# A change to a kernel

A Trainium2 kernel in raw Bass. Each change is traced through the code before it is run; then its result is given, and at the end why.

## The inputs

From the reference program:

~~~python
kernel_name = 'mk_gnn_ffn_d1_gnn_r32_7d39a7'
_drawn_inputs = setup_inputs
def setup_inputs(seed: int=0):
    np.random.seed(seed)
    _w = jnp.asarray
    def _rec_inputs():
        import jax
        import jax.numpy as jnp
        _gk = jax.random.key(seed)
        x = -0.0002117 + 1 * jax.random.normal(jax.random.fold_in(_gk, 1), (3125, 256), jnp.float32)
        src = jax.random.randint(jax.random.fold_in(_gk, 2), (50000,), 0, 3125, jnp.int32)
        dst = jax.random.randint(jax.random.fold_in(_gk, 3), (50000,), 0, 3125, jnp.int32)
        _o = jnp.argsort(dst, stable=True)
        src = src[_o]
        dst = dst[_o]
        return (x, src, dst)
    x, src, dst = _rec_inputs()
    def _L0_gnn_setup():
        import jax, jax.numpy as jnp
        import numpy as np
        N_NODES = 3125
        N_EDGES = 100000
        D = 256
        key = jax.random.key(seed)
        ks = jax.random.split(key, 6)
        x = jax.random.normal(ks[0], (N_NODES, D), dtype=jnp.float32)
        edge_src = jax.random.randint(ks[1], (N_EDGES,), 0, N_NODES, dtype=jnp.int32)
        edge_dst = jax.random.randint(ks[2], (N_EDGES,), 0, N_NODES, dtype=jnp.int32)
        w = jnp.ones((1,), dtype=jnp.float32) * 3.0
        W1 = jax.random.normal(ks[3], (64, D), dtype=jnp.float32) * 0.05
        W2 = jax.random.normal(ks[4], (32, 64), dtype=jnp.float32) * 0.1
        W3 = jax.random.normal(ks[5], (D, 32), dtype=jnp.float32) * 0.1
        return {'x': x, 'edge_src': edge_src, 'edge_dst': edge_dst, 'w': w, 'W1': W1, 'W2': W2, 'W3': W3}
    _L0_gnn_all = _L0_gnn_setup()
    _L0_gnn_in = {k: v for k, v in _L0_gnn_all.items() if k in ('w', 'W1', 'W2', 'W3')}
    del _L0_gnn_all
    def _L0_ffn_setup():
        import jax, jax.numpy as jnp
        import numpy as np
        TOP_K = 2
        key = jax.random.key(seed)
        ks = jax.random.split(key, 4)
        B, L, D, H, E = (8, 128, 256, 1024, 8)
        s = 0.02
        return {'x': jax.random.normal(ks[0], (B, L, D), jnp.float32), 'Wg': jax.random.normal(ks[1], (D, E), jnp.float32) * s, 'bg': jnp.zeros((E,), jnp.float32), 'W1': jax.random.normal(ks[2], (E, D, H), jnp.float32) * s, 'b1': jnp.zeros((E, H), jnp.float32), 'W2': jax.random.normal(ks[3], (E, H, D), jnp.float32) * s, 'b2': jnp.zeros((E, D), jnp.float32)}
    _L0_ffn_all = _L0_ffn_setup()
    _L0_ffn_in = {k: v for k, v in _L0_ffn_all.items() if k in ('Wg', 'bg', 'W1', 'b1', 'W2', 'b2')}
    del _L0_ffn_all
    return {'x': x, 'src': src, 'dst': dst, 'L0_gnn_w': _L0_gnn_in['w'], 'L0_gnn_W1': _L0_gnn_in['W1'], 'L0_gnn_W2': _L0_gnn_in['W2'], 'L0_gnn_W3': _L0_gnn_in['W3'], 'L0_ffn_Wg': _L0_ffn_in['Wg'], 'L0_ffn_bg': _L0_ffn_in['bg'], 'L0_ffn_W1': _L0_ffn_in['W1'], 'L0_ffn_b1': _L0_ffn_in['b1'], 'L0_ffn_W2': _L0_ffn_in['W2'], 'L0_ffn_b2': _L0_ffn_in['b2']}
def setup_inputs(seed=0):
    import zlib
    import numpy as np
    out = dict(_drawn_inputs(seed))
    spreads = {'L0_ffn_bg': (0.0, 0.328), 'L0_ffn_b1': (0.0, 0.633), 'L0_ffn_b2': (0.0, 0.1)}
    factors = {}
    for name, (base, spread) in spreads.items():
        noise = np.random.default_rng([zlib.crc32(name.encode()), seed]).standard_normal(out[name].shape)
        drawn = base * np.exp(spread * noise) if base else spread * noise
        out[name] = jnp.asarray(drawn.astype(out[name].dtype))
    for name, factor in factors.items():
        out[name] = (out[name] * factor).astype(out[name].dtype)
    return out
~~~

## The kernel

This version passes the check below. Parts that the changes do not touch are left out, as marked.

~~~python
import math
from contextlib import ExitStack
import concourse.bass as bass
from concourse import mybir
P = 128
NODES, D, EDGES = 3125, 256, 50000
F1, F2 = 64, 32
EXPERTS, HID, TOPK = 8, 1024, 2
TILES = -(-NODES // P)
ROWS = TILES * P
TAIL = NODES - (TILES - 1) * P
# ... lines 12 to 24 stand in the diff
GAP_RING = 4
# ... lines 26 to 32 stand in the diff
CHUNK = 1024
CHUNKS = 2 * EXPERTS * D * HID // (P * CHUNK)
HALF = CHUNK // 2
# ... lines 36 to 38 left out
Z_SCALE, X_SCALE, W_SCALE, H_SCALE = 2.0**5, 2.0**11, 2.0**8, 2.0**4
PADDED_POSITION = 65536.0
def gnn_moe(nc, x, src, dst, w, w1gT, w2gT, w3gT, wg, bg, weights, b1, b2, out):
    fp32, fp16, i32 = mybir.dt.float32, mybir.dt.float16, mybir.dt.int32
    ALU, ACT, AX = mybir.AluOpType, mybir.ActivationFunctionType, mybir.AxisListType
    z_table = nc.dram_tensor("z_table", (ROWS, P), fp16).ap()
    x_table = nc.dram_tensor("x_table", (ROWS + P, 2 * D), fp16).ap()
    ctx = ExitStack()
    with ctx:
        def sb(name, shape, dt=fp32):
            return ctx.enter_context(nc.sbuf_tensor(name, shape, dt))
        def sem(name):
            return ctx.enter_context(nc.semaphore(name))
        w_hi = sb("w_hi", [P, CHUNKS * 1024], fp16)
        w_lo = sb("w_lo", [P, CHUNKS * 1024], fp16)
        shared = sb("shared", [P, EXPERTS * HID])
        z_ring = shared[:, 0:Z_SLOTS * P // 2].bitcast(fp16)
        hot = shared[:, Z_SLOTS * P // 2:(Z_SLOTS + HOT_RING) * P // 2].bitcast(fp16).rearrange(
# ... lines 57 to 77 stand in the diff
            return spare[:, a:a + n]
        def sort_tiles(cols):
            blocks, pairs = TILES, cols + TILES - 1
            at = dict(
                is_block=sort_part(blocks * cols // 2).bitcast(fp16),
                running=sort_part(blocks * cols // 2 + 1).bitcast(fp16),
                low=sort_part(PERM_RING * P // 2).bitcast(fp16).rearrange("p (r n) -> p r n", r=PERM_RING),
                high=sort_part(PERM_RING * (cols + pairs) // 2).bitcast(fp16).rearrange("p (r n) -> p r n", r=PERM_RING),
                gap=sort_part(GAP_RING * pairs // 2).bitcast(fp16).rearrange("p (r n) -> p r n", r=GAP_RING),
                past=sort_part(pairs // 2).bitcast(fp16))
            for name in ("block_i", "place_i", "tile_i"):
                at[name] = sort_part(cols).bitcast(i32)
            for name in ("block", "base", "in_block", "to", "low_f", "tile_f", "less_pair"):
                at[name] = sort_part(cols)
# ... lines 92 to 101 stand in the diff
        xn2T = [a.rearrange("p (j d) -> p j d", j=GROUP)
                for a in (shared[:, TILES * D:(TILES + GROUP) * D],
# ... lines 104 to 111 stand in the diff
        w3_parts = sb("w3_parts", [3 * F2, D], fp16)
        wgate = sb("wgate", [P, 2, EXPERTS])
        bg_rep = sb("bg_rep", [P, EXPERTS])
        w_rep = sb("w_rep", [P, 1])
        ident = sb("ident", [P, P])
        ident16 = sb("ident16", [P, P], fp16)
        w_ident = sb("w_ident", [P, P])
        fold = sb("fold", [P, F1])
        zero16 = sb("zero16", [P, P], fp16)
# ... lines 121 to 131 left out
        rstd = sb("rstd", [P, TILES])
        nmr = sb("nmr", [P, TILES])
# ... lines 134 to 158 left out
        SLOT_COLS = 5
# ... lines 160 to 172 left out
        before = rows_flat[:, P:2 * P]
# ... lines 174 to 183 left out
        h_hi, h_lo, hT_hi, hT_lo = halves[0:2], halves[2:4], halves[4:6], halves[6:8]
        x_rows = [xs_flat[:, 4 * HID:4 * HID + D].bitcast(fp16), z_flat[:, HID + D:HID + 2 * D].bitcast(fp16)]
        assert 4 * HID + D <= TILES * D - EXPERTS * D
# ... lines 187 to 192 stand in the diff
        ps_ends = ps[0:TILES, 7 * BANK + 260:7 * BANK + 261]
        ps_path = ps[0:1, 7 * BANK + 264:7 * BANK + 264 + P]
        ps_idle = ps[:, 6 * BANK:7 * BANK]
        ps_u = ps[0:F1, 0:GROUP * P]
# ... lines 197 to 199 left out
        ps_count = ps[:, 0:2 * TE]
        ps_slot = ps[:, BANK:BANK + 2 * SLOT_TILES]
        ps_hid = ps[:, 0:HID]
# ... lines 203 to 212 stand in the diff
            "h_lo_ok y_ps y_a_ok y_ok y_scattered "
        ).split()}
        held = {e.engine: sem(f"held{n}") for n, e in enumerate((nc.gpsimd, nc.vector))}
        z_in = [sem(f"z_in{j}") for j in range(Z_SEMS)]
# ... lines 217 to 220 left out
        x_in = [sem(f"x_in{g}") for g in range(GROUPS)]
        x1_stored = [sem(f"x1_stored{g}") for g in range(GROUPS)]
        table_z = z_table.rearrange("(i p) c -> p i c", p=P)
        table_x = x_table.rearrange("(i p) c -> p i c", p=P)
# ... lines 225 to 233 stand in the diff
            return ap.rearrange("p (o k) -> p o k", o=1).broadcast_to([P, n, ap.shape[1]])
        def bcast_in(ap, n):
            return ap.rearrange("p (k o) -> p k o", o=1).broadcast_to([P, ap.shape[1], n])
        def peeled(eng, n):
            yield 0
            with eng.Fori(1, n) as i:
                yield i
        def freed(eng, name, n):
            if not (isinstance(n, int) and n <= 0):
                eng.wait_ge(S[name], n)
        def hold(eng):
            eng.sem_inc(held[eng.engine], 1)
# ... lines 246 to 251 stand in the diff
            for g in range(GROUPS):
                tiles = slice(g * GROUP, min((g + 1) * GROUP, full))
                sp.dma_start(xs[:, tiles, :], x[tiles.start * P:tiles.stop * P, :].rearrange(
# ... lines 255 to 261 stand in the diff
            sp.dma_start(wgate[:, :, :], wg.rearrange("(c p) e -> p c e", p=P)).then_inc(S["params_in"], 16)
            sp.dma_start(bg_rep[:, :], bg.rearrange("(o e) -> o e", o=1).broadcast_to([P, EXPERTS])).then_inc(S["params_in"], 16)
            sp.dma_start(w_rep[:, :], w.rearrange("(o e) -> o e", o=1).broadcast_to([P, 1])).then_inc(S["params_in"], 16)
            with sp.Fori(0, GROUPS) as g:
                sp.wait_ge(S["z_lo"], g + 1)
                sp.dma_start(table_z[:, bass.ds(g * GROUP, GROUP), :],
                             z_tab[:, bass.ds(g * GROUP, GROUP), :]).then_inc(S["z_stored"], 16)
            for s in range(2):
                sp.dma_start(stage[:, s, :], wflat[0, :, s * HALF:(s + 1) * HALF]).then_inc(w_in[s], 16)
# ... lines 271 to 281 left out
            for g in range(GROUPS):
                group = slice(g * GROUP, (g + 1) * GROUP)
# ... lines 284 to 303 left out
        def _(pool):
# ... lines 305 to 323 left out
            pool.wait_ge(S["const_chain"], 15)
            select(fold[:, :], ALU.not_equal, 1.0, -F1, [[-1, F1]], 1)
            imprecise = dict(allow_small_or_imprecise_dtypes=True)
            for ap, pattern, base, mult in (
# ... lines 328 to 333 stand in the diff
                (row_iota[:, :], [[0, TOPK], [P, TILES]], 1, 1),
# ... lines 335 to 358 stand in the diff
            pool.iota(lo_iota, pattern=[[1, P]], base=0, channel_multiplier=0, **imprecise).then_inc(S["const2"], 1)
            pool.wait_ge(S["const2"], 2)
            pool.affine_select(out=before, in_=before, compare_op=ALU.is_gt, fill=0.0, base=0,
                               pattern=[[1, P]], channel_multiplier=-1).then_inc(S["const2"], 1)
            pool.sem_inc(S["values_ok"], 4)
            with pool.Fori(0, TOPK * TILES // (2 * SLOT_COLS)) as i:
                for s in range(2):
                    cols = bass.ds(i * (2 * SLOT_COLS) + s * SLOT_COLS, SLOT_COLS)
# ... lines 367 to 374 left out
            def gather(t):
                if t > 1:
                    pool.wait_ge(S["tok_ps"], t - 1)
                pool.indirect_dma_start(
                    out=x_rows[t % 2], out_offset=None, in_=x_table,
                    in_offset=bass.IndirectOffsetOnAxis(ap=slot_row[:, t:t + 1], axis=0)).then_inc(tok_in[t % 2], 16)
            def scatter(t):
# ... lines 382 to 384 left out
                pool.indirect_dma_start(
                    out=out, out_offset=bass.IndirectOffsetOnAxis(ap=slot_row[:, t:t + 1], axis=0),
                    in_=y_b, in_offset=None, compute_op=ALU.add).then_inc(S["y_scattered"], 16)
# ... lines 388 to 393 left out
        @block.vector
        def _(dve):
            dve.memset(xs[:, full:TILES, :], 0.0).then_inc(S["zeros"], 1)
# ... lines 397 to 402 stand in the diff
                    dve.bn_stats(bn[:, i, :], xs[:, i, :]).then_inc(S[n_stats], 1)
                dve.wait_ge(S[n_stats], (g + 1) * GROUP)
                for i in range(g * GROUP, (g + 1) * GROUP):
                    dve.bn_aggr(mv[:, i, :], bn[:, i, :]).then_inc(S[n_aggr], 1)
            def scales(batches, b, n_std, n_rstd, n_nmr):
                part = batches[b]
                dve.wait_ge(S[n_std], b + 1)
                dve.reciprocal(rstd[:, part], std[:, part]).then_inc(S[n_rstd], 1)
                dve.wait_ge(S[n_rstd], b + 1)
# ... lines 412 to 423 stand in the diff
            def z_halves(g):
# ... lines 425 to 432 stand in the diff
                                  ALU.subtract).then_inc(S["z_lo"], 1)
            chained = [0]
            def sort_step(ins):
# ... lines 436 to 438 left out
            def rank(c):
                at, cols, pairs = sorts[c], COLS[c], PAIRS[c]
# ... lines 441 to 474 left out
                dve.scalar_tensor_tensor(at["less_pair"], at["tile_f"], -1.0, at["block"],
                                         ALU.mult, ALU.subtract).then_inc(S["ranked"], 1)
                dve.wait_ge(S["lanes_ok"], 2 * c + 1)
                dve.wait_ge(S["paths_ps"], c + 1)
                if c > 1:
                    dve.wait_ge(S["pair_done"], FIRST_PAIR[c - 1])
                path = ps_path[:, 0:pairs]
                dve.tensor_scalar(paths[:, 0, c % 2, 0:pairs], path, float(P), None, ALU.mult).then_inc(S["paths_ok"], 1)
                dve.scalar_tensor_tensor(paths[:, 1, c % 2, 0:pairs], path, float(-P), iota128[0:1, 0:pairs],
                                         ALU.mult, ALU.add).then_inc(S["paths_ok"], 1)
            def permute(c, j):
                at, cols = sorts[c], COLS[c]
                n, slot, one = FIRST_TILE[c] + j, j % PERM_RING, slice(j, j + 1)
                if j >= PERM_RING:
                    dve.wait_ge(S["perm_done"], n + 1 - PERM_RING)
                high = at["high"][:, slot]
                dve.tensor_scalar(at["low"][:, slot], iota0[:, :], at["low_f"][:, one], None, ALU.is_equal)
                dve.tensor_scalar(high[:, 0:cols], iota1[:, 0:cols], at["tile_f"][:, one], at["to"][:, one],
                                  ALU.is_equal, ALU.mult).then_inc(S["perm_in"], 1)
            def sorted_out(c):
                cols, n = COLS[c], FIRST_TILE[c]
                dve.wait_ge(S["perm_done"], n + cols)
                dve.tensor_scalar(dst_i[:, n:n + cols], ps_perm[:, 0:cols], float(CENTER), None,
                                  ALU.add).then_inc(S["sorted_ok"], 1)
                dve.tensor_copy(lanes[:, FIRST_PAIR[c]:FIRST_PAIR[c + 1]],
                                ps_perm[:, cols:cols + PAIRS[c]]).then_inc(S["lanes_ok"], 1)
            def one_hot(c, i):
                n = FIRST_PAIR[c] + i
                if n >= HOT_RING:
# ... lines 504 to 548 stand in the diff
                dve.wait_ge(S["lanes_ok"], 2 * c + 2)
                for i in range(PAIRS[c]):
                    if c + 1 < SORTS:
                        for j in share(i, PAIRS[c], COLS[c + 1], AHEAD):
                            permute(c + 1, j)
# ... lines 554 to 562 stand in the diff
            def low_h2(g):
                low = slice(F2, 2 * F2)
                dve.wait_ge(S["h2_hi"], g + 1)
                dve.scalar_tensor_tensor(hid2T[low, :], ps_h2[low, :], 0.0, hid2T[low, :],
                                         ALU.max, ALU.subtract).then_inc(S["h2_ok"], 1)
            def x1_rows(g):
                rows = xs[:, g * GROUP:(g + 1) * GROUP, :].rearrange("p j d -> p (j d)")
                dve.wait_ge(S["h3_sb_ok"], g + 1)
                dve.tensor_tensor(rows, h3_sb[g % 2], rows, ALU.add).then_inc(S["x1_ok"], 1)
                dve.wait_ge(S["x1_ok"], g + 1)
                stats(g, ("stats2", "aggr2"))
            def x_low(g):
                group = slice(g * GROUP, (g + 1) * GROUP)
# ... lines 576 to 706 left out
            tile(TURNS - 1, 0)
            tile(TURNS - 1, 1, last=True)
            add_b2(SLOT_TILES - 2)
# ... lines 710 to 715 stand in the diff
            def load_table(function):
                act.activation(unread[:, :], eps_t[:, :], function).then_inc(S["table_loaded"], 1)
            def deviations(part, n_aggr, n_std):
# ... lines 719 to 725 stand in the diff
                for j in range(GROUP):
                    act.wait_ge(S[n_ps], GROUP * g + (j + 1))
# ... lines 728 to 735 stand in the diff
                    act.wait_ge(S["ranked"], c + 1)
                if j >= GAP_RING:
                    act.wait_ge(S["pair_in"], FIRST_TILE[c] + j + 1 - GAP_RING)
                act.activation(at["gap"][:, j % GAP_RING], iota1[:, 0:PAIRS[c]], ACT.Abs,
                               bias=at["less_pair"][:, j:j + 1]).then_inc(S["gap_ok"], 1)
            def pair_hot(c, j):
                at, n = sorts[c], FIRST_TILE[c] + j
                if j + 1 < COLS[c]:
                    gap(c, j + 1)
                act.wait_ge(S["gap_ok"], n + 1)
                if j >= PERM_RING:
                    act.wait_ge(S["perm_done"], n + 1 - PERM_RING)
# ... lines 748 to 753 stand in the diff
            def rows(i):
                row = xs[:, i, :]
                act.activation(row, row, ACT.Identity, bias=nmr[:, i:i + 1], scale=rstd1[:, i:i + 1]).then_inc(S["xs_ok"], 1)
            gap(0, 0)
# ... lines 758 to 764 stand in the diff
                for i in range(PAIRS[c]):
# ... lines 766 to 777 stand in the diff
            act.wait_ge(S["w_lo_ok"], 2 * CHUNKS)
            def h3_rows(g):
                act.wait_ge(S["h3_ps"], g + 1)
                freed(act, "x1_ok", g - 1)
                act.activation(h3_sb[g % 2], ps_h3, ACT.Relu, scale=1.0 / (H_SCALE * W_SCALE)).then_inc(S["h3_sb_ok"], 1)
            for g in range(GROUPS):
                act.wait_ge(S["u_ps"], g + 1)
                freed(act, "h2_ps", g)
                act.activation(hid1T[0:F1, :], ps_u, ACT.Relu, scale=H_SCALE / Z_SCALE).then_inc(S["h1_ok"], 1)
# ... lines 787 to 793 left out
            for g in range(GROUPS):
                group = slice(g * GROUP, (g + 1) * GROUP)
# ... lines 796 to 829 left out
            weigh(SLOT_TILES - 1)
        @block.tensor
        def _(pe):
# ... lines 833 to 841 stand in the diff
                    pe.wait_ge(S[n_rows], GROUP * g + (j + 1))
                    freed(pe, n_sb, GROUP * g + (j + 1 - GROUP))
                    for c in range(2):
                        last = pe.transpose(ps_t[j][:, c * P:(c + 1) * P], rows[:, j, c * P:(c + 1) * P], ident[:, :])
                    last.then_inc(S[n_ps], 1)
            def z_product(g):
                freed(pe, "z_lo", g - 1)
                for j in range(GROUP):
                    pe.wait_ge(S["xnT_sb"], GROUP * g + (j + 1))
                    for c in range(2):
                        last = pe.matmul(ps_z[g % 2][:, j * F1:(j + 1) * F1], xnT[g % 2][:, j, c * P:(c + 1) * P],
                                         w1g[:, c, :], start=c == 0, stop=c == 1)
                last.then_inc(S["z_ps"], 1)
            def ranks(c):
                cols = COLS[c]
# ... lines 857 to 863 left out
            def path(c):
                pe.wait_ge(S["past_ok"], c + 1)
                pe.matmul(ps_path[:, 0:PAIRS[c]], ones16[0:TILES, 0:1], sorts[c]["past"][0:TILES, 0:PAIRS[c]],
                          start=True, stop=True).then_inc(S["paths_ps"], 1)
            def permute(c, j):
                at, cols = sorts[c], COLS[c]
                pe.wait_ge(S["perm_in"], FIRST_TILE[c] + j + 1)
                pe.wait_ge(S["pair_in"], FIRST_TILE[c] + j + 1)
                if j == 0:
                    pe.wait_ge(S["paths_ok"], 2 * c + 2)
                pe.matmul(ps_perm[:, 0:cols + PAIRS[c]], at["low"][:, j % PERM_RING], at["high"][:, j % PERM_RING],
                          start=j == 0, stop=j == cols - 1).then_inc(S["perm_done"], 1)
            def pair_values(c, i, which, most):
                at = paths[:, which, c % 2, i:i + PAIR_LOADS]
# ... lines 878 to 880 left out
            def pair(c, i, block, tile):
                n = FIRST_PAIR[c] + i
                if i < COLS[c]:
                    t = FIRST_TILE[c] + i
                    pe.wait_ge(z_in[t % Z_SEMS], 16 * (t // Z_SEMS) + 16)
# ... lines 886 to 906 stand in the diff
                    path(c + 1)
                pe.wait_ge(S["paths_ok"], 2 * c + 2)
                for i in range(PAIRS[c]):
# ... lines 910 to 929 stand in the diff
                freed(pe, "h2_ok", g)
                pe.matmul(ps_h2[:, 0:BANK], w2g[:, :], hid1T[0:F1, 0:BANK], start=True, stop=True)
                pe.matmul(ps_h2[:, BANK:], w2g[:, :], hid1T[0:F1, BANK:], start=True, stop=True).then_inc(S["h2_ps"], 1)
            def widen(g):
                pe.wait_ge(S["h2_ok"], g + 1)
                freed(pe, "h3_sb_ok", g)
                for j in range(GROUP):
                    last = pe.matmul(ps_h3[:, j * D:(j + 1) * D], hid2T[0:3 * F2, j * P:(j + 1) * P], w3_parts[:, :],
# ... lines 938 to 948 left out
            def gates(g):
                for j in range(GROUP):
                    at = (g * GROUP + j) * EXPERTS
                    pe.wait_ge(S["xn2T_sb"], GROUP * g + (j + 1))
                    for c in range(2):
                        last = pe.matmul(ps_gate[:, at:at + EXPERTS], xn2T[g % 2][:, j, c * P:(c + 1) * P], wgate[:, c, :],
# ... lines 955 to 1066 left out
~~~

## The check

Each version is built for the chip and then run in the instruction-level simulator with its race detector on. The run must end, and the outputs must be finite and agree with the reference within bounds. A version can fail by a data race, a semaphore race, a deadlock, NaN or inf, wrong values, a read of memory that it has not written, or a refusal by the build. The simulator fills memory that was never written with NaN and refuses most reads of bytes that still belong to an earlier tile.

## Change 1, to the kernel above

~~~diff
--- before.py
+++ after.py
@@ -12,13 +12,17 @@
 GROUP = 5
 GROUPS = TILES // GROUP
 EDGE_TILES = 392
-COLS = (24, 48, 80, 80, 80, 80)
-FIRST_TILE = (0, 24, 72, 152, 232, 312)
-PAIRS = (48, 72, 104, 104, 104, 104)
-FIRST_PAIR = (0, 48, 120, 224, 328, 432, 536)
-HALVES = (3, 6, 12, 12, 12, 19)
+DENSE = 32
+DENSE_COLS = 1600
+DENSE_HOTS = 3
+COLS = (48, 64, 80, 84, 84)
+FIRST_TILE = (32, 80, 144, 224, 308)
+PAIRS = (72, 88, 104, 108, 108)
+FIRST_PAIR = (0, 72, 160, 264, 372, 480)
+HALVES = (0, 6, 14, 20, 24)
+LATE_HALVES = 10
 SORTS = len(COLS)
-Z_SLOTS = 80
+Z_SLOTS = 84
 Z_SEMS = 16
 HOT_RING = 16
 PERM_RING = 8
@@ -26,7 +30,8 @@
 PAIR_LOADS = 4
 AHEAD = 0.45
 HALVES_AHEAD = 0.8
-ROWS_WINDOW = 3
+DENSE_AHEAD = 0.7
+ROWS_WINDOW = 4
 BANK = 512
 SLOT_TILES = (TOPK * NODES + EXPERTS * (P - 1)) // P
 TURNS = SLOT_TILES // 2
@@ -57,21 +62,34 @@
             "p (r n) -> p r n", r=HOT_RING)
         iota0, iota128 = (shared[:, (Z_SLOTS + HOT_RING + n) * P // 2:(Z_SLOTS + HOT_RING + n + 1) * P // 2].bitcast(fp16)
                           for n in range(2))
-        paths = shared[0:1, (Z_SLOTS + HOT_RING + 2) * P // 2:].bitcast(i32).rearrange("o (w h i) -> o w h i", w=2, h=2)
+        taken = (Z_SLOTS + HOT_RING + 2) * P // 2
+        paths = shared[0:1, taken:taken + 4 * PAIRS[-1]].bitcast(i32).rearrange("o (w h i) -> o w h i", w=2, h=2)
+        taken += 4 * PAIRS[-1]
+        dense_rows = [shared[:, a:a + P // 2].bitcast(fp16)
+                      for a in range(taken, EXPERTS * HID - P // 2 + 1, P // 2)][:DENSE]
+        late = CHUNKS * 1024 - LATE_HALVES * HALF
+        dense_rows += [w_hi[:, a:a + P] for a in range(late, late + (DENSE - len(dense_rows)) * P, P)]
+        late += (DENSE - (EXPERTS * HID - taken) // (P // 2)) * P
+        dense_iota = w_hi[:, late:late + DENSE_COLS]
+        assert late + 2 * DENSE_COLS + 4 * DENSE <= CHUNKS * 1024
         agg_sb = shared[:, 0:ROWS]
         b1_rep = shared[:, :]
         xs = sb("xs", [P, TILES, D])
         z32 = sb("z32", [P, TILES, F1])
+        z32_16 = z32[:, :, :].rearrange("p i f -> p (i f)").bitcast(fp16)
+        dense_hot = [z32_16[:, 0:DENSE_COLS], z32_16[:, DENSE_COLS:2 * DENSE_COLS],
+                     w_hi[:, late + DENSE_COLS:late + 2 * DENSE_COLS]]
+        late += 2 * DENSE_COLS
+        dense_src = w_hi[:, late:late + 4 * DENSE].bitcast(fp32).rearrange("p (h n) -> p h n", h=2)
         stage = sb("stage", [P, 2, HALF])
-        lanes = sb("lanes", [P, FIRST_PAIR[SORTS]])
+        lanes = sb("lanes", [P, max(FIRST_PAIR[SORTS], 2 * D)])
         src_i = sb("src_i", [P, EDGE_TILES], i32)
         dst_i = sb("dst_i", [P, EDGE_TILES], i32)
         spare = w_lo[:, (CHUNKS - 16) * 1024:].bitcast(fp32)
-        xn = spare[:, 0:GROUP * D].rearrange("p (j d) -> p j d", j=GROUP)
-        xnT = [spare[:, n * GROUP * D:(n + 1) * GROUP * D].rearrange("p (j d) -> p j d", j=GROUP) for n in (1, 2)]
-        z_tab = spare[:, 3 * GROUP * D:3 * GROUP * D + TILES * F1].bitcast(fp16).rearrange(
+        xnT = [spare[:, n * GROUP * D:(n + 1) * GROUP * D].rearrange("p (j d) -> p j d", j=GROUP) for n in (0, 1)]
+        z_tab = spare[:, 2 * GROUP * D:2 * GROUP * D + TILES * F1].bitcast(fp16).rearrange(
             "p (i c) -> p i c", i=TILES)
-        free = [3 * GROUP * D + TILES * F1]
+        free = [2 * GROUP * D + TILES * F1]
         def sort_part(n):
             a = free[0]
             free[0] += n
@@ -92,10 +110,10 @@
             return at
         sorts = [sort_tiles(COLS[0])]
         free[0] = spare.shape[1] - HALVES[-1] * HALF // 2
-        sorts.append(sort_tiles(COLS[1]))
-        free[0] = spare.shape[1] - HALVES[-1] * HALF // 2
-        sorts += [sort_tiles(COLS[2])] * (SORTS - 2)
-        assert free[0] <= spare.shape[1]
+        for cols in COLS[1:]:
+            free[0] = spare.shape[1] - HALVES[-1] * HALF // 2
+            sorts.append(sort_tiles(cols))
+            assert free[0] <= spare.shape[1]
         assert sum(HALVES) == 2 * CHUNKS
         hid1T = shared[:, ROWS:ROWS + GROUP * P]
         x_tab = shared[:, 0:TILES * D].bitcast(fp16).rearrange("p (i c) -> p i c", i=TILES)
@@ -104,8 +122,6 @@
                           z32[:, :, :].rearrange("p i f -> p (i f)")[:, 0:GROUP * D])]
         hid2T = stage[:, :, :].rearrange("p s n -> p (s n)")[:, 0:GROUP * P // 2].bitcast(fp16)
         h3_sb = [shared[:, ROWS + GROUP * P + n * GROUP * D:ROWS + GROUP * P + (n + 1) * GROUP * D] for n in range(2)]
-        z_now = stage[:, :, :].rearrange("p s n -> p (s n)")[:, GROUP * P:GROUP * P + GROUP * F1].rearrange(
-            "p (j f) -> p j f", j=GROUP)
         w1g = sb("w1g", [P, 2, F1])
         w2g = sb("w2g", [F1, P])
         w3g = sb("w3g", [3 * F2, D])
@@ -187,6 +203,7 @@
         ps = ctx.enter_context(nc.psum_tensor("ps", [P, 8 * BANK], fp32))
         ps_t = [ps[:, j * BANK:j * BANK + D] for j in range(GROUP)]
         ps_z = [ps[:, b * BANK:b * BANK + GROUP * F1] for b in (5, 6)]
+        ps_sums = ps[:, 7 * BANK:7 * BANK + F1]
         ps_agg = ps[:, 0:ROWS]
         ps_perm = ps[:, 7 * BANK:7 * BANK + 232]
         ps_rank = ps[:, 7 * BANK + 232:7 * BANK + 232 + TILES]
@@ -203,10 +220,10 @@
         ps_xT = ps[:, 4 * BANK:4 * BANK + D].bitcast(fp16)
         ps_y = ps[:, 5 * BANK:5 * BANK + D]
         S = {n: sem(n) for n in (
-            "table_loaded w3_hi_ok w3_ok h2_hi h3_sb_ok z_now_ok const2 rstd1_ok zero_rows params_in edges_in consts zeros const_chain stats aggr std_ok rstd_ok nmr_ok xn_ok "
+            "table_loaded w3_hi_ok w3_ok h2_hi h3_sb_ok const2 rstd1_ok zero_rows params_in edges_in w1g_in sums_ps w1g_ok z_added consts zeros const_chain stats aggr std_ok rstd_ok nmr_ok "
             "xs_ok xnT_ps xnT_sb z_ps z32_ok z_hi z_lo z_stored wident_ok "
             "sort_chain scan_ok ranks_ps past_ok paths_ps paths_ok ranked gap_ok pair_in perm_in perm_done sorted_ok lanes_ok "
-            "hot_ok pair_done w_hi_ok w_lo_ok agg_copied u_ps h1_ok h2_ps h2_ok h3_ps x1_ok "
+            "dense_src_ok dense_ok dense_done hot_ok pair_done w_hi_ok w_lo_ok agg_copied u_ps h1_ok h2_ps h2_ok h3_ps x1_ok "
             "stats2 aggr2 std2_ok rstd2_ok nmr2_ok xn2_ok xn2T_ps xn2T_sb gates_ps x_hi x_lo "
             "x_stored chain exp_in exp_ok counts_in counts_ps lo_hot_ok values_ok hot_hi_ok slot_cols slots_ps "
             "tables_ok biases_in biases2_in tok_ps tok_sb hid_ps hb_ok gelu_ok h_hi_ok "
@@ -225,9 +242,9 @@
         table_x1 = out.rearrange("(i p) c -> p i c", p=P)
         wflat = weights.rearrange("(q p) n -> q p n", p=P)
         full = TILES - 1
-        BATCHES_1 = (slice(0, 3 * GROUP), slice(3 * GROUP, TILES))
+        BATCHES_1 = tuple(slice(g * GROUP, (g + 1) * GROUP) for g in range(GROUPS))
         BATCHES_2 = (slice(0, 3 * GROUP), slice(3 * GROUP, TILES))
-        PARAMS = 10
+        PARAMS = 9
         def zeros_wide(n):
             return zero16[:, 0:1].broadcast_to([P, n])
         def bcast(ap, n):
@@ -246,6 +263,16 @@
         def share(i, of, n, ahead=1.0):
             upto = lambda k: min(n, math.ceil(n * k / (of * ahead)))
             return range(upto(i), upto(i + 1))
+        def halves_at(c, i):
+            done = sum(HALVES[:c])
+            if c + 1 < SORTS:
+                return [done + n for n in share(i, PAIRS[c], HALVES[c], HALVES_AHEAD)]
+            early, first = HALVES[c] - LATE_HALVES, math.ceil(PAIRS[c] * DENSE_AHEAD) + 1
+            if i < first:
+                return [done + n for n in share(i, PAIRS[c], early, DENSE_AHEAD)]
+            return [done + early + n for n in share(i - first, PAIRS[c] - first, LATE_HALVES, 0.95)]
+        def dense_at(c, i):
+            return share(i, PAIRS[c], 2 * DENSE, DENSE_AHEAD) if c + 1 == SORTS else ()
         block = ctx.enter_context(nc.Block())
         @block.sync
         def _(sp):
@@ -255,7 +282,6 @@
                     "(i p) d -> p i d", p=P)).then_inc(x_in[g], 16)
             sp.wait_ge(S["zeros"], 1)
             sp.dma_start(xs[0:TAIL, full, :], x[full * P:NODES, :]).then_inc(x_in[GROUPS - 1], 16)
-            sp.dma_start(w1g[:, :, :], w1gT.rearrange("(c p) f -> p c f", p=P)).then_inc(S["params_in"], 16)
             for n in range(3):
                 sp.dma_start(w2g[:, n * F2:(n + 1) * F2], w2gT).then_inc(S["params_in"], 16)
                 sp.dma_start(w3g[n * F2:(n + 1) * F2, :], w3gT).then_inc(S["params_in"], 16)
@@ -328,6 +354,7 @@
                 (iota0[:, :], [[1, P]], 0, 0),
                 (iota1[:, :], [[1, P]], 1, 0),
                 (iota128[:, :], [[P, P]], 0, 0),
+                (dense_iota, [[1, DENSE_COLS]], 0, 0),
                 (block_less1[:, :], [[0, 1]], -1, 1),
                 (e_iota[:, :], [[1, EXPERTS]], -EXPERTS, 0),
                 (hi_iota[:, :], [[1, SLOT_TILES]], 0, 0),
@@ -335,24 +362,24 @@
                 (trash_iota[:, :], [[0, 1]], ROWS + 1, 1),
             ):
                 pool.iota(ap, pattern=pattern, base=base, channel_multiplier=mult, **imprecise).then_inc(S["const_chain"], 1)
-            pool.wait_ge(S["const_chain"], 24)
+            pool.wait_ge(S["const_chain"], 25)
             pool.sem_inc(S["consts"], 1)
+            def gather_z(n, rows):
+                if n >= Z_SEMS:
+                    pool.wait_ge(z_in[n % Z_SEMS], 16 * (n // Z_SEMS))
+                pool.indirect_dma_start(
+                    out=rows, out_offset=None, in_=z_table,
+                    in_offset=bass.IndirectOffsetOnAxis(ap=dst_i[:, n:n + 1], axis=0)).then_inc(z_in[n % Z_SEMS], 16)
+            pool.wait_ge(S["edges_in"], 32)
             pool.wait_ge(S["z_stored"], 16 * GROUPS)
+            for n in range(DENSE):
+                gather_z(n, dense_rows[n])
             for c in range(SORTS):
                 pool.wait_ge(S["sorted_ok"], c + 1)
                 for t in range(COLS[c]):
-                    n = FIRST_TILE[c] + t
                     if c > 0 and t % 8 == 0 and t < COLS[c - 1]:
                         pool.wait_ge(S["pair_done"], FIRST_PAIR[c - 1] + min(t + 8 + TILES - 1, PAIRS[c - 1]))
-                    if n >= Z_SEMS:
-                        pool.wait_ge(z_in[n % Z_SEMS], 16 * (n // Z_SEMS))
-                    pool.indirect_dma_start(
-                        out=z_ring[:, t * P:(t + 1) * P], out_offset=None, in_=z_table,
-                        in_offset=bass.IndirectOffsetOnAxis(ap=dst_i[:, n:n + 1], axis=0)).then_inc(z_in[n % Z_SEMS], 16)
-            pool.wait_ge(S["w_lo_ok"], 2 * CHUNKS)
-            for g in peeled(pool, GROUPS):
-                freed(pool, "u_ps", g)
-                pool.tensor_copy(z_now[:, :, :], z32[:, bass.ds(g * GROUP, GROUP), :]).then_inc(S["z_now_ok"], 1)
+                    gather_z(FIRST_TILE[c] + t, z_ring[:, t * P:(t + 1) * P])
             pool.wait_ge(S["pair_done"], FIRST_PAIR[SORTS])
             pool.memset(ones, 1.0).then_inc(S["const2"], 1)
             pool.memset(before, 1.0).then_inc(S["const2"], 1)
@@ -397,6 +424,7 @@
             dve.memset(eps_t[:, :], EPS).then_inc(S["zeros"], 1)
             dve.memset(w2g[:, 3 * F2:], 0.0).then_inc(S["zeros"], 1)
             dve.memset(zero16[:, :], 0.0).then_inc(S["zeros"], 1)
+            dve.memset(lanes[:, 0:P], 1.0).then_inc(S["zeros"], 1)
             def stats(g, names):
                 n_stats, n_aggr = names
                 for i in range(g * GROUP, (g + 1) * GROUP):
@@ -412,12 +440,12 @@
                 dve.scalar_tensor_tensor(nmr[:, part], mv[:, part, 0], -1.0, rstd[:, part],
                                          ALU.mult, ALU.mult).then_inc(S[n_nmr], 1)
                 dve.wait_ge(S[n_nmr], b + 1)
-            def normalize(g):
-                for j in range(GROUP):
-                    i = bass.ds(g * GROUP + j, 1)
-                    freed(dve, "xnT_ps", GROUP * g + (j + 1 - GROUP))
-                    dve.tensor_scalar(xn[:, j, :], xs[:, i, :].rearrange("p i d -> p (i d)"),
-                                      rstd[:, i], nmr[:, i], ALU.mult, ALU.add).then_inc(S["xn_ok"], 1)
+            def centre():
+                dve.wait_ge(S["w1g_in"], 16)
+                dve.wait_ge(S["sums_ps"], 1)
+                for c in range(2):
+                    dve.scalar_tensor_tensor(w1g[:, c, :], ps_sums, -1.0 / D, w1g[:, c, :],
+                                             ALU.mult, ALU.add).then_inc(S["w1g_ok"], 1)
             def x_stats(g):
                 dve.wait_ge(x_in[g], 32 if g == GROUPS - 1 else 16)
                 stats(g, ("stats", "aggr"))
@@ -425,8 +453,9 @@
                 group = slice(g * GROUP, (g + 1) * GROUP)
                 dve.wait_ge(S["z_ps"], g + 1)
                 pz = ps_z[g % 2].rearrange("p (j f) -> p j f", f=F1)
-                dve.tensor_scalar(z32[:, group, :], pz, Z_SCALE, None, ALU.mult).then_inc(S["z32_ok"], 1)
-                dve.tensor_scalar(z_tab[:, group, 0:F1], pz, Z_SCALE, None, ALU.mult).then_inc(S["z_hi"], 1)
+                by_row = bcast_in(rstd[:, group], F1)
+                dve.scalar_tensor_tensor(z32[:, group, :], pz, Z_SCALE, by_row, ALU.mult, ALU.mult).then_inc(S["z32_ok"], 1)
+                dve.scalar_tensor_tensor(z_tab[:, group, 0:F1], pz, Z_SCALE, by_row, ALU.mult, ALU.mult).then_inc(S["z_hi"], 1)
                 dve.wait_ge(S["z32_ok"], g + 1)
                 dve.wait_ge(S["z_hi"], g + 1)
                 dve.tensor_tensor(z_tab[:, group, F1:P], z32[:, group, :], z_tab[:, group, 0:F1],
@@ -504,45 +533,53 @@
                     dve.wait_ge(S["pair_done"], n + 1 - HOT_RING)
                 dve.tensor_scalar(hot[:, n % HOT_RING, :], iota1[:, :], lanes[:, n:n + 1], None,
                                   ALU.is_equal).then_inc(S["hot_ok"], 1)
+            def dense_hots(k):
+                if k == 0:
+                    dve.wait_ge(S["z_added"], TILES)
+                if k >= DENSE_HOTS:
+                    dve.wait_ge(S["dense_done"], k + 1 - DENSE_HOTS)
+                dve.tensor_scalar(dense_hot[k % DENSE_HOTS], dense_iota, dense_src[:, k % 2, k // 2:k // 2 + 1], None,
+                                  ALU.is_equal).then_inc(S["dense_ok"], 1)
             def low_weights(n):
                 at = slice(n * HALF, (n + 1) * HALF)
                 dve.wait_ge(S["w_hi_ok"], n + 1)
                 dve.scalar_tensor_tensor(w_lo[:, at], stage[:, n % 2, :], W_SCALE, w_hi[:, at],
                                          ALU.mult, ALU.subtract).then_inc(S["w_lo_ok"], 1)
-            for g in range(3):
-                x_stats(g)
+            x_stats(0)
+            centre()
+            x_stats(1)
             scales(BATCHES_1, 0, "std_ok", "rstd_ok", "nmr_ok")
-            normalize(0)
-            normalize(1)
+            x_stats(2)
+            scales(BATCHES_1, 1, "std_ok", "rstd_ok", "nmr_ok")
+            z_halves(0)
             x_stats(3)
-            normalize(2)
-            z_halves(0)
+            scales(BATCHES_1, 2, "std_ok", "rstd_ok", "nmr_ok")
+            z_halves(1)
             x_stats(4)
-            scales(BATCHES_1, 1, "std_ok", "rstd_ok", "nmr_ok")
-            normalize(3)
-            z_halves(1)
-            normalize(4)
+            scales(BATCHES_1, 3, "std_ok", "rstd_ok", "nmr_ok")
+            z_halves(2)
+            scales(BATCHES_1, 4, "std_ok", "rstd_ok", "nmr_ok")
+            z_halves(3)
+            z_halves(4)
+            dve.wait_ge(S["params_in"], 16 * PARAMS)
             dve.wait_ge(S["edges_in"], 32)
             dve.wait_ge(S["consts"], 1)
-            z_halves(2)
+            dve.tensor_scalar(w_ident[:, :], ident[:, :], w_rep[:, 0:1], None, ALU.mult).then_inc(S["wident_ok"], 1)
             rank(0)
-            for j in range(PERM_RING):
-                permute(0, j)
-            z_halves(3)
-            z_halves(4)
-            for j in range(PERM_RING, COLS[0]):
+            for j in range(COLS[0]):
                 permute(0, j)
             sorted_out(0)
+            for h in range(2):
+                dve.tensor_scalar(dense_src[:, h, :], src_i[:, 0:DENSE], float(-h * DENSE_COLS), None,
+                                  ALU.add).then_inc(S["dense_src_ok"], 1)
             dve.tensor_scalar(rstd1[:, :], rstd[:, :], 1.0, None, ALU.add).then_inc(S["rstd1_ok"], 1)
-            dve.wait_ge(S["params_in"], 16 * PARAMS)
-            dve.tensor_scalar(w_ident[:, :], ident[:, :], w_rep[:, 0:1], None, ALU.mult).then_inc(S["wident_ok"], 1)
             dve.tensor_scalar(w3_parts[:, :], w3g[:, :], W_SCALE, None, ALU.mult).then_inc(S["w3_hi_ok"], 1)
             dve.wait_ge(S["w3_hi_ok"], 1)
             low = slice(2 * F2, 3 * F2)
             dve.scalar_tensor_tensor(w3_parts[low, :], w3g[low, :], W_SCALE, w3_parts[low, :],
                                      ALU.mult, ALU.subtract).then_inc(S["w3_ok"], 1)
             dve.wait_ge(S["z_stored"], 16 * GROUPS)
-            low_done = 0
+            dve.wait_ge(S["dense_src_ok"], 2)
             for c in range(SORTS):
                 if c + 1 < SORTS:
                     rank(c + 1)
@@ -554,9 +591,10 @@
                             if j == COLS[c + 1] - 1:
                                 sorted_out(c + 1)
                     one_hot(c, i)
-                    for n in share(i, PAIRS[c], HALVES[c], HALVES_AHEAD):
-                        low_weights(low_done + n)
-                low_done += HALVES[c]
+                    for k in dense_at(c, i):
+                        dense_hots(k)
+                    for n in halves_at(c, i):
+                        low_weights(n)
             half = 3 * BANK
             dve.wait_ge(S["pair_done"], FIRST_PAIR[SORTS])
             dve.tensor_copy(agg_sb[:, half:ROWS], ps_agg[:, half:ROWS]).then_inc(S["agg_copied"], 1)
@@ -710,6 +748,7 @@
             add_b2(SLOT_TILES - 1)
         @block.scalar
         def _(act):
+            act.dma_start(w1g[:, :, :], w1gT.rearrange("(c p) f -> p c f", p=P)).then_inc(S["w1g_in"], 16)
             act.dma_start(src_i[:, :], src).then_inc(S["edges_in"], 16)
             act.dma_start(dst_i[:, :], dst).then_inc(S["edges_in"], 16)
             act.wait_ge(S["zeros"], 4)
@@ -719,7 +758,6 @@
                 act.wait_ge(S[n_aggr], part.stop)
                 act.activation(std[:, part], mv[:, part, 1], ACT.Sqrt, bias=eps_t[:, 0:1]).then_inc(S[n_std], 1)
             load_table(ACT.Sqrt)
-            deviations(BATCHES_1[0], "aggr", "std_ok")
             def copy_transposed(g, target, names, buffers=1):
                 n_ps, n_sb, n_free = names
                 freed(act, n_free, g + 1 - buffers)
@@ -728,8 +766,7 @@
                     act.activation(target[:, j, :], ps_t[j], ACT.Copy).then_inc(S[n_sb], 1)
             for g in range(GROUPS):
                 copy_transposed(g, xnT[g % 2], ("xnT_ps", "xnT_sb", "z_ps"), 2)
-                if g == 2:
-                    deviations(BATCHES_1[1], "aggr", "std_ok")
+                deviations(BATCHES_1[g], "aggr", "std_ok")
             def gap(c, j):
                 at = sorts[c]
                 if j == 0:
@@ -748,6 +785,8 @@
                 act.activation(at["high"][:, j % PERM_RING, COLS[c]:], at["gap"][:, j % GAP_RING], ACT.Relu,
                                bias=at["in_block"][:, j:j + 1], scale=float(-P)).then_inc(S["pair_in"], 1)
             def high_weights(n):
+                if n == 2 * CHUNKS - LATE_HALVES:
+                    act.wait_ge(S["dense_done"], 2 * DENSE)
                 act.wait_ge(w_in[n % 2], 16 * (n // 2) + 16)
                 act.activation(w_hi[:, n * HALF:(n + 1) * HALF], stage[:, n % 2, :], ACT.Copy,
                                scale=W_SCALE).then_inc(S["w_hi_ok"], 1)
@@ -758,7 +797,6 @@
             for j in range(COLS[0]):
                 pair_hot(0, j)
             act.wait_ge(S["rstd1_ok"], 1)
-            high_done = 0
             for c in range(SORTS):
                 if c + 1 < SORTS:
                     gap(c + 1, 0)
@@ -766,12 +804,11 @@
                     if c + 1 < SORTS:
                         for j in share(i, PAIRS[c], COLS[c + 1], AHEAD):
                             pair_hot(c + 1, j)
-                    for n in share(i, PAIRS[c], HALVES[c], HALVES_AHEAD):
-                        high_weights(high_done + n)
+                    for n in halves_at(c, i):
+                        high_weights(n)
                     if c == ROWS_WINDOW:
                         for n in share(i, PAIRS[c], TILES):
                             rows(n)
-                high_done += HALVES[c]
             half = 3 * BANK
             act.wait_ge(S["pair_done"], FIRST_PAIR[SORTS])
             act.activation(agg_sb[:, 0:half], ps_agg[:, 0:half], ACT.Copy).then_inc(S["agg_copied"], 1)
@@ -833,9 +870,20 @@
             def keep_busy(n):
                 with pe.Fori(0, n) as _i:
                     pe.matmul(ps_idle, zero16[:, 0:P], zeros_wide(BANK), start=True, stop=True)
-            pe.wait_ge(S["zeros"], 4)
-            keep_busy(26)
+            pe.wait_ge(S["zeros"], 5)
+            keep_busy(8)
+            pe.wait_ge(S["w1g_in"], 16)
+            for c in range(2):
+                last = pe.matmul(ps_sums, lanes[:, 0:P], w1g[:, c, :], start=c == 0, stop=c == 1)
+            last.then_inc(S["sums_ps"], 1)
             pe.wait_ge(S["consts"], 1)
+            def x_transposes(g):
+                pe.wait_ge(x_in[g], 32 if g == GROUPS - 1 else 16)
+                for j in range(GROUP):
+                    freed(pe, "xnT_sb", GROUP * g + (j + 1 - GROUP))
+                    for c in range(2):
+                        last = pe.transpose(ps_t[j][:, c * P:(c + 1) * P], xs[:, g * GROUP + j, c * P:(c + 1) * P], ident[:, :])
+                    last.then_inc(S["xnT_ps"], 1)
             def transposes(g, rows, names, banks=range(GROUP)):
                 n_rows, n_ps, n_sb = names
                 for j in banks:
@@ -886,21 +934,35 @@
                 pe.wait_ge(S["hot_ok"], n + 1)
                 pe.matmul(ps_agg[:, bass.ds(block, P)], z_ring[:, bass.ds(tile, P)], hot[:, n % HOT_RING, :],
                           start=False, stop=False, skip_group_check=True).then_inc(S["pair_done"], 1)
-            transposes(0, xn, ("xn_ok", "xnT_ps", "xnT_sb"))
-            pe.wait_ge(S["params_in"], 16 * PARAMS)
+            def dense(k):
+                t, a = k // 2, k % 2 * DENSE_COLS
+                if k % 2 == 0:
+                    pe.wait_ge(z_in[t % Z_SEMS], 16 * (t // Z_SEMS) + 16)
+                pe.wait_ge(S["dense_ok"], k + 1)
+                cuts = [n for n in range(0, ROWS, BANK) if a < n < a + DENSE_COLS]
+                for b, e in zip([a] + cuts, cuts + [a + DENSE_COLS]):
+                    last = pe.matmul(ps_agg[:, b:e], dense_rows[t], dense_hot[k % DENSE_HOTS][:, b - a:e - a],
+                                     start=False, stop=False, skip_group_check=True)
+                last.then_inc(S["dense_done"], 1)
+            x_transposes(0)
+            pe.wait_ge(S["w1g_ok"], 2)
             for g in range(GROUPS - 1):
-                transposes(g + 1, xn, ("xn_ok", "xnT_ps", "xnT_sb"))
+                x_transposes(g + 1)
                 z_product(g)
+            z_product(GROUPS - 1)
+            pe.wait_ge(S["z_lo"], GROUPS)
+            for a in range(0, ROWS, BANK):
+                b = min(a + BANK, ROWS)
+                pe.matmul(ps_agg[:, a:b], zero16[:, 0:P], zeros_wide(b - a), start=True, stop=False,
+                          skip_group_check=True)
             ranks(0)
-            z_product(GROUPS - 1)
             path(0)
+            pe.wait_ge(S["wident_ok"], 1)
             for j in range(COLS[0]):
                 permute(0, j)
-            banks = [(a, min(a + BANK, ROWS)) for a in range(0, ROWS, BANK)]
-            pe.wait_ge(S["z_lo"], GROUPS)
-            for a, b in banks:
-                pe.matmul(ps_agg[:, a:b], zero16[:, 0:P], zeros_wide(b - a), start=True, stop=False,
-                          skip_group_check=True)
+                if j < TILES:
+                    pe.matmul(ps_agg[0:F1, j * P:(j + 1) * P], z32[:, j, :], w_ident[:, :], start=False, stop=False,
+                              skip_group_check=True).then_inc(S["z_added"], 1)
             for c in range(SORTS):
                 if c + 1 < SORTS:
                     ranks(c + 1)
@@ -910,20 +972,19 @@
                     if c + 1 < SORTS:
                         for j in share(i, PAIRS[c], COLS[c + 1], AHEAD):
                             permute(c + 1, j)
+                    for k in dense_at(c, i):
+                        dense(k)
                     if i % PAIR_LOADS == 0:
                         blocks = pair_values(c, i, 0, TILES - 1)
                         tiles = pair_values(c, i, 1, Z_SLOTS - 1)
                     pair(c, i, blocks[i % PAIR_LOADS], tiles[i % PAIR_LOADS])
-            pe.wait_ge(S["wident_ok"], 1)
             pe.wait_ge(S["w3_ok"], 1)
             pe.wait_ge(S["agg_copied"], 2)
             def fold_halves(g):
                 freed(pe, "h1_ok", g)
-                pe.wait_ge(S["z_now_ok"], g + 1)
-                for j in range(GROUP):
-                    pe.matmul(ps_u[:, j * P:(j + 1) * P], fold[:, :], agg_sb[:, bass.ds(g * GROUP * P + j * P, P)],
-                              start=True, stop=False)
-                    last = pe.matmul(ps_u[:, j * P:(j + 1) * P], z_now[:, j, :], w_ident[:, :], start=False, stop=True)
+                for a, n in ((0, BANK), (BANK, GROUP * P - BANK)):
+                    last = pe.matmul(ps_u[:, a:a + n], fold[:, :], agg_sb[:, bass.ds(g * GROUP * P + a, n)],
+                                     start=True, stop=True)
                 last.then_inc(S["u_ps"], 1)
             def middle(g):
                 pe.wait_ge(S["h1_ok"], g + 1)
~~~

### Trace

1. The diff, hunk by hunk.
 - Constants: `DENSE = 32`; `COLS`, `FIRST_TILE` (now starting at 32), `PAIRS`, `FIRST_PAIR`, `HALVES`, `LATE_HALVES`; `Z_SLOTS` 84; `ROWS_WINDOW` 4.
 - Layout: `paths` bounded; new `dense_rows`, `dense_iota`, `dense_hot`, `dense_src` over `shared`, `w_hi`, `z32`; `lanes` widened; `xn` and `z_now` gone; `xnT`, `z_tab` and the sort parts moved; one `sorts` entry per later sort.
 - PSUM: `ps_sums` in bank 7. Semaphores: `w1g_in`, `sums_ps`, `w1g_ok`, `z_added`, `dense_*` come; `xn_ok`, `z_now_ok` go. `PARAMS` is 9 and `BATCHES_1` has five slices.
 - Sync: the w1g load leaves. GpSimd: one more iota, `const_chain` 25, dense gathers, no `z_now` copy.
 - Vector: `lanes` set to 1.0, `centre`, rstd folded into `z_halves`, `dense_hots`, new order.
 - Scalar: loads w1g, deviations per group, a `dense_done` wait before the late halves.
 - Tensor: column sums, transposes of raw `xs`, dense matmuls, the w*z product added in `ps_agg`, wider `fold_halves`.

2. Table sums. COLS add to 360, and 360 + 32 = 392 = `EDGE_TILES`. PAIRS are COLS + 24. FIRST_PAIR ends at 480. CHUNKS is 32, and HALVES add to 64 = 2 * CHUNKS. FIRST_TILE runs 32, 80, 144, 224, 308, which are true edge-tile numbers with the dense tiles first.

3. Layout in `shared`. `taken` = (84 + 16 + 2) * 64 = 6528, plus 432 = 6960. The dense rows start at 6960, 7024, ..., 8112, which makes 19, ending at 8176 of 8192. The other 13 lie in `w_hi` from 32768 - 5120 = 27648 to 29312. `dense_iota` ends at 30912, the third `dense_hot` at 32512 and `dense_src` at 32640, so the assert holds.

4. Sort parts. `spare` has 8192 words. `sorts[0]` starts at 2560 + 1600 = 4160 and takes 600 + 601 + 512 + 480 + 144 + 36 + 144 + 336 = 2853, ending at 7013. The later ones start at 8192 - 24 * 256 = 2048. The 84-column part takes 1050 + 1051 + 512 + 768 + 216 + 54 + 252 + 588 = 4491, ending at 6539. Everything fits.

5. First stage: is w1g centred safely? Scalar loads it (`w1g_in`). Tensor waits for 16, multiplies by `lanes[:, 0:P]`, which is the fifth `zeros` increment and covered by `pe.wait_ge(S["zeros"], 5)`, and increments `sums_ps`. `centre` waits for both and increments `w1g_ok` twice; Tensor waits for 2 before the first `z_product`. `ps_sums` is the only PSUM operand of that Vector instruction; the Trainium skill's PSUM page allows one.

6. Can the group pipeline stall? Tensor does `x_transposes(0)`, waits for `w1g_ok`, then `x_transposes(1)`, `z_product(0)`. Scalar copies group 0 and does `deviations(0)`; group 1 may follow because `xnT` has two buffers. `scales(0)` gets std 1 and `scales(1)` gets std 2. `z_halves(0)` gives `z_lo` 1, which `z_product(2)` needs; `z_product(3)` needs `z_lo` 2, given by `z_halves(1)` after `scales(2)`, whose std 3 needs only Scalar's group 2 copy and `aggr` 15. `z_halves(4)` ends it. `rstd` is read behind Vector's `n_rstd` and `n_nmr` waits, and `by_row` is a zero-step SBUF input. No cycle appears up to here.

7. `const_chain`: one iota is added to the loop and the wait goes from 24 to 25. It agrees.

8. The first sort on Scalar, with the new `FIRST_TILE[0]`. `gap(0, 0)` waits for `ranked` 1 and increments `gap_ok`. Then `for j in range(COLS[0]): pair_hot(0, j)` starts at j = 0: `at, n = sorts[c], FIRST_TILE[c] + j` gives n = 32. `gap(c, j + 1)` makes `gap_ok` 2. Then `act.wait_ge(S["gap_ok"], n + 1)` asks for 33.

9. Question: can anything bring `gap_ok` to 33? Its visible increment is one per `gap` call, and `gap` is called only by Scalar, once ahead of each `pair_hot`. At this wait exactly two calls have been made, and the third lies in `pair_hot(0, 1)`, behind the wait. Another engine would have to supply the remaining 31. The diff adds no `sem_inc` on `gap_ok`. With the former `FIRST_TILE[0]` of 0 the wait was 1, so the old counts were met with no offset; an unchanged left-out line has no reason to supply 32. Scalar stops here.

10. The same offset on the other engines. Vector's `permute(0, j)` for j = 0 to 7 has no wait and brings `perm_in` to 8. At j = 8 it computes n = 40 and waits for `perm_done` >= 40 + 1 - 8 = 33. Tensor's `permute(0, 0)` waits for `perm_in` >= 32 + 0 + 1 = 33 and `pair_in` >= 33. `perm_in` stands at 8 and `pair_in` at 0, so `perm_done` stays 0. Even with Scalar free, Vector and Tensor would hold each other. `sorted_out(0)` would ask for `perm_done` 32 + 48 = 80 where only 48 products exist.

11. Could the dense tiles supply those counts? They use `z_in` (correctly numbered: 0 to 31, then `FIRST_TILE[c] + t`), `dense_ok` and `dense_done`. `dense_hots` increments `dense_ok`, `dense` increments `dense_done`, and neither touches `gap_ok`, `pair_in`, `perm_in` or `perm_done`. They also come after `sorted_out(0)` on Vector. So `z_in` is the only count for which the new base of 32 is true.

12. Remaining places, briefly. GpSimd issues 32 dense gathers after `edges_in` 32 and `z_stored` 80, then waits for `sorted_ok` 1 for ever. The z32 reuse as `dense_hot` is held back by `z_added` 25. The late `w_hi` halves wait for `dense_done` 64. The dense cuts (512, 1024, 1536 for the lower half; 2048, 2560, 3072 for the upper) keep each matmul within a bank. None of these is reached except the gathers.

13. Could another fault be met sooner? The stretch before the sort has its ordering in steps 5 and 6. The `ps_agg` clearing follows `z_lo` 5, so bank 5 and 6 readers have finished, and `z_product` has waited for `xnT_sb`, so Scalar's bank 0 to 4 readers have too. The layout asserts hold. The stop in step 8 comes on every schedule: a Scalar wait for 33 at a count of 2, with Vector and Tensor stuck on the same shifted base. The forecast is a deadlock in the first sort.

Verdict before the run: it deadlocks (chance of passing: 3 in 100).

### Result

The version deadlocked.

~~~text
DeadlockException: Deadlock detected!
simulate(): machine quiescent with 29 timeline(s) still parked — deadlock:
  core 0 I-18740: parked on SemWait { wait: SyncWait { sync_type: semaphore, id: 150, ant_name: Some("w_lo_ok"), wait_mode: sem_ge_reg, wait_value: None, wait_reg: Some("SP_tmp_102") }, receive_overhead_ns: 0 }
  core 0 I-2881: parked on SemWait { wait: SyncWait { sync_type: semaphore, id: 141, ant_name: Some("perm_done"), wait_mode: sem_ge_imm, wait_value: Some(33), wait_reg: None }, receive_overhead_ns: 7 }
  core 0 I-6004: parked on SemWait { wait: SyncWait { sync_type: semaphore, id: 138, ant_name: Some("gap_ok"), wait_mode: sem_ge_imm, wait_value: Some(33), wait_reg: None }, receive_overhead_ns: 8 }
[cut]
~~~

## Trying a fix

Steps 8 and 10 found this fault. The `gap_ok` wait for 33 is Scalar's `pair_hot(0, 0)`; `perm_done` at 33 is Vector's `permute(0, 8)`. Subtracting `DENSE` from sort counts only cures both, `pair_in`, `perm_in` and `sorted_out`; true tile numbers stay.

~~~diff
--- before.py
+++ after.py
@@ -514,5 +514,5 @@
             def permute(c, j):
                 at, cols = sorts[c], COLS[c]
-                n, slot, one = FIRST_TILE[c] + j, j % PERM_RING, slice(j, j + 1)
+                n, slot, one = FIRST_TILE[c] - DENSE + j, j % PERM_RING, slice(j, j + 1)
                 if j >= PERM_RING:
                     dve.wait_ge(S["perm_done"], n + 1 - PERM_RING)
@@ -523,5 +523,5 @@
             def sorted_out(c):
                 cols, n = COLS[c], FIRST_TILE[c]
-                dve.wait_ge(S["perm_done"], n + cols)
+                dve.wait_ge(S["perm_done"], n - DENSE + cols)
                 dve.tensor_scalar(dst_i[:, n:n + cols], ps_perm[:, 0:cols], float(CENTER), None,
                                   ALU.add).then_inc(S["sorted_ok"], 1)
@@ -773,9 +773,9 @@
                     act.wait_ge(S["ranked"], c + 1)
                 if j >= GAP_RING:
-                    act.wait_ge(S["pair_in"], FIRST_TILE[c] + j + 1 - GAP_RING)
+                    act.wait_ge(S["pair_in"], FIRST_TILE[c] - DENSE + j + 1 - GAP_RING)
                 act.activation(at["gap"][:, j % GAP_RING], iota1[:, 0:PAIRS[c]], ACT.Abs,
                                bias=at["less_pair"][:, j:j + 1]).then_inc(S["gap_ok"], 1)
             def pair_hot(c, j):
-                at, n = sorts[c], FIRST_TILE[c] + j
+                at, n = sorts[c], FIRST_TILE[c] - DENSE + j
                 if j + 1 < COLS[c]:
                     gap(c, j + 1)
@@ -916,6 +916,6 @@
             def permute(c, j):
                 at, cols = sorts[c], COLS[c]
-                pe.wait_ge(S["perm_in"], FIRST_TILE[c] + j + 1)
-                pe.wait_ge(S["pair_in"], FIRST_TILE[c] + j + 1)
+                pe.wait_ge(S["perm_in"], FIRST_TILE[c] - DENSE + j + 1)
+                pe.wait_ge(S["pair_in"], FIRST_TILE[c] - DENSE + j + 1)
                 if j == 0:
                     pe.wait_ge(S["paths_ok"], 2 * c + 2)
~~~

The sort counts now start at 1 and end at 360, the sum of `COLS`, while `dst_i` columns and `z_in` keep true tile numbers. No space changes. The risk is what the stop hid: the dense products, the late `w_hi` halves, and GpSimd's memsets after `pair_done`, which lost the `w_lo_ok` and `u_ps` waits and write memory placed by left-out lines. Their printed counts agree, so a pass is more likely than not. Chance of passing: 72 in 100.

The patched version passed the check.

The pass confirms the cause: with the sort counts lowered by `DENSE`, the sort and the dense path run to the end with right values; the patched version was not run on a chip. It cures the fault and gives up no part of the change and no overlap. The six lines were tested only together. The risk named over GpSimd's memsets rested on left-out lines, and the race detector reported nothing there. No printed use of `FIRST_TILE` still needs mending.

## Why change 1 failed

The rule comes from the code: a wait must not exceed the increments that can precede it. In the earlier kernel `FIRST_TILE[0]` was 0, so the edge-tile number and the sort count agreed, and one table could serve both. A chip would hang too; the Trainium skill's page on debugging hangs names unsatisfiable semaphore waits as a cause. Not run on one.

The trace in hindsight. The forecast of the trace was right. Steps 8 and 9 decided it, and step 10 derived the second wait in the message. Recounted, the layout sums (6960, 19 rows, 32640, 7013, 6539) and the table sums (360, 480, 64) hold. One detail is false: step 1 calls `lanes` widened, but its width goes from 536 columns (the old `FIRST_PAIR[SORTS]`) to `max(480, 2 * D)` = 512, so it is narrowed; the forecast does not rest on it.

Step 9 rested partly on a guess that no left-out line supplies the missing 31 increments; the result settles that. The stand-off between Vector and Tensor in step 10 is a second form of the same fault, and the patched version removes it as well.

To carry over. When a table of starting indices gets a nonzero base, take each wait that uses it and check whether its semaphore also counts the items skipped; here `z_in` did, while `gap_ok`, `pair_in`, `perm_in` and `perm_done` did not.
